# A change to a kernel

A Trainium2 kernel in raw Bass. Each change is traced through the code before it is run; then its result is given, and at the end why.

## The inputs

The reference program's inputs, by name, type and shape:

~~~text
L0_attn_hidden_states: float32 [4, 1024, 512]
L0_attn_Wq: float32 [512, 512]
L0_attn_Wk: float32 [512, 512]
L0_attn_Wv: float32 [512, 512]
L0_attn_Wo: float32 [512, 512]
L0_attn_bank_weights: float32 [16, 4]
L0_attn_memories: float32 [4, 16, 32, 32]
L0_attn_memory_norms: float32 [4, 16, 32]
L0_ffn_w_gate: float32 [512, 2048]
L0_ffn_w_up: float32 [512, 2048]
L0_ffn_w_down: float32 [2048, 512]
L0_c: float32 [4, 512]
L0_wmod: float32 [512, 3072]
~~~

## The kernel

This version passes the check below. Parts that the changes do not touch are left out, as marked.

~~~python
from contextlib import ExitStack
import concourse.bass as bass
from concourse import mybir
F32 = mybir.dt.float32
F32R = mybir.dt.float32r
BF16 = mybir.dt.bfloat16
U16 = mybir.dt.uint16
ALU = mybir.AluOpType
ACT = mybir.ActivationFunctionType
AX_X = mybir.AxisListType.X
P = 128
D = 512
T = 512
S = T // P
SLOTS = 2
K = D // P
B = 4
NB = 4
DH = 32
HG = P // DH
HALF = P // 2
PAIR = 2
J = 4
# ... lines 24 to 28 left out
QUAD = P // DH
SA, CA, GA, SB, CB, GB = range(6)
def adaln_kernel(nc, x, wqT, woT, bank_w, mem_hd, norm_hd, w_gate, w_up, w_down, cT, wmod, out):
    tokens = x.shape[0]
    NT = tokens // T
    TB = NT // B
    hidden = w_gate.shape[1]
    CHUNKS = hidden // CH
    PASSES = CHUNKS // SLOTS
    NT2 = NT * PASSES
    x1_dram = nc.dram_tensor("x1_scratch", (tokens, D), F32, kind="Internal").ap()
    acc_dram = nc.dram_tensor("acc_scratch", (tokens, D), F32, kind="Internal").ap()
    bits_dram = nc.dram_tensor("xn2_bits_scratch", (NT, T, 2 * D), U16, kind="Internal").ap()
    gate_dram = nc.dram_tensor("gates_scratch", (2, B, D), F32, kind="Internal").ap()
    def tiled(dram):
        return dram.rearrange("(t p s) d -> t p s d", p=P, s=S)
    x_t, x1_t, acc_t, out_t = tiled(x), tiled(x1_dram), tiled(acc_dram), tiled(out)
    with ExitStack() as ctx:
        def sem(name):
            return ctx.enter_context(nc.semaphore(name))
# ... lines 49 to 54 stand in the diff
            wq_hi = sba("wq_hi", [P, K, D], F32R)
            wq_lo = sba("wq_lo", [P, K, D], F32R)
            h1_hi = sba("h1_hi", [P, K, T], F32R)
            h1_lo = sba("h1_lo", [P, K, T], F32R)
            xn1 = sba("xn1", [P, S, D])
            h1_full = sba("h1_full", [P, K, T])
            exp_q = sba("exp_q", [P, 2, T])
            x_ring = sba("x_ring", [P, X_RING, S, D])
            sigma = sba("sigma", [P, K, T])
            sigma_hi = sba("sigma_hi", [P, K, T], F32R)
            sigma_lo = sba("sigma_lo", [P, K, T], F32R)
            mem_hi = sba("mem_hi", [P, K, NB * HALF], F32R)
            mem_lo = sba("mem_lo", [P, K, NB * HALF], F32R)
            banks_r0 = sba("banks_r0", [P, K, NB, P])
            with ExitStack() as setup_only:
                wmod_sb = setup_only.enter_context(nc.sbuf_tensor("wmod_sb", [P, 2, K, D], F32))
            banks_r = [banks_r0, sba("banks_r1", [P, K, NB, P])]
            wq_raw = banks_r0[:].rearrange("p a b c -> p a (b c)")
            combT_hi = [sba(f"combT_hi{i}", [P, K, P], F32R) for i in range(2)]
            combT_lo = [sba(f"combT_lo{i}", [P, K, P], F32R) for i in range(2)]
            combined = sba("combined", [P, K, P])
# ... lines 76 to 82 stand in the diff
            ident = sba("ident", [P, P])
            ones = sba("ones", [P, P])
            norm_raw = sba("norm_raw", [P, K, NB])
            norm_bd = sba("norm_bd", [P, K, DH])
            norm_rows = sba("norm_rows", [P, T])
            bank_sb = sba("bank_sb", [P, K * HG, NB])
            bank_red = sba("bank_red", [P, K * HG])
            active_sum = sba("active_sum", [P, NB])
            bank_gate = sba("bank_gate", [P, K, NB, HG])
            inv_norm = sba("inv_norm", [P, S, K, NB * HG])
            cT_sb = sba("cT_sb", [P, K, B])
            silu_c = sba("silu_c", [P, K, DH])
            gates = sba("gates", [P, 2, P])
            gate_sign = sba("gate_sign", [P, 2, P])
            mod_rows = gate_sign
            first_rows = gates
            ln_raw = sba("ln_raw", [P, 2, S, 6])
            ln_mv = sba("ln_mv", [P, 2, S, 2])
            ln_var = sba("ln_var", [P, 2, S])
            ln_sd = sba("ln_sd", [P, 2, S])
            ln_rstd = sba("ln_rstd", [P, 2, S])
            ln_shift = sba("ln_shift", [P, 2, S])
        def sbb(name, shape, dt=F32):
# ... lines 106 to 118 stand in the diff
        h_act = sbb("h_act", [P, SLOTS, J, T])
        h_abs = sbb("h_abs", [P, J, T])
        pair_hi = sbb("pair_hi", [P, 2, T])
        pair_lo = sbb("pair_lo", [P, 2, T])
        first_wins = sbb("first_wins", [P, 2, T], BF16)
        both_of = sbb("both_of", [P, 2, T], BF16)
        one_each = sbb("one_each", [P, 1, T], BF16)
        keep = sbb("keep", [P, J, T], BF16)
        hs_hi = sbb("hs_hi", [P, J, T], F32R)
        hs_lo = sbb("hs_lo", [P, J, T], F32R)
        y = over_x1[:, 0]
# ... lines 130 to 136 stand in the diff
        small_in, norm_in, wq_in, wo_in = map(sem, ("small_in", "norm_in", "wq_in", "wo_in"))
        wmod_in = [sem(f"wmod_in{i}") for i in range(6)]
        x_in = [sem(f"x_in{i}") for i in range(X_RING)]
        gates_out, ga_in, x1_out, bits_out = map(sem, ("gates_out", "ga_in", "x1_out", "bits_out"))
        ident_zero, ident_ready, consts_ready, setup_dve = map(sem, (
            "ident_zero", "ident_ready", "consts_ready", "setup_dve"))
        silu_c_ready, mods_mm, rows_mm, rows_done, gates_mm, active_mm, mods_ready, gates_ready = map(sem, (
            "silu_c_ready", "mods_mm", "rows_mm", "rows_done", "gates_mm", "active_mm", "mods_ready", "gates_ready"))
        gate_sign_done, gate_abs_done, norm_bd_ready = map(sem, ("gate_sign_done", "gate_abs_done", "norm_bd_ready"))
# ... lines 146 to 151 left out
        xn1_done, t1_done, h1_full_done, h1_hi_done, h1_lo_done = map(sem, (
            "xn1_done", "t1_done", "h1_full_done", "h1_hi_done", "h1_lo_done"))
        q_done, exp_done, neg_done, sigma_done, sigma_hi_done, sigma_lo_done = map(sem, (
            "q_done", "exp_done", "neg_done", "sigma_done", "sigma_hi_done", "sigma_lo_done"))
# ... lines 156 to 160 left out
        wo_done, attn_scaled_done, x1_done = map(sem, ("wo_done", "attn_scaled_done", "x1_done"))
        xn2_done, bits_done = map(sem, ("xn2_done", "bits_done"))
        w_in = [sem(f"w_in{i}") for i in range(3 * CHUNKS)]
        w_hi_done, w_lo_dve, w_lo_pool = map(sem, ("w_hi_done", "w_lo_dve", "w_lo_pool"))
        bits_in, bits_joined, h2_done, h2_hi_done, h2_lo_done = map(sem, (
            "bits_in", "bits_joined", "h2_done", "h2_hi_done", "h2_lo_done"))
# ... lines 167 to 171 left out
        block = ctx.enter_context(nc.Block())
        def w_dram(c, m):
            cols = slice(c * CH, (c + 1) * CH)
            if m == 2:
                return w_down[cols, :].rearrange("(p j) d -> p j d", j=J)
            return (w_gate, w_up)[m].rearrange("(k p) i -> p k i", p=P)[:, :, cols]
        def w_stage(c, m):
            return y if (c, m) == (1, 1) else w_raw[:].rearrange("p (a b) -> p a b", b=CH)
        def w_split_views(c, m):
# ... lines 181 to 187 stand in the diff
        RANK = {cm: i for i, cm in enumerate(SPLITS)}
        DVE_SPLITS = 4
        def w_lo_wait(eng, cm):
            if RANK[cm] < DVE_SPLITS:
                eng.wait_ge(w_lo_dve, RANK[cm] + 1)
            else:
                eng.wait_ge(w_lo_pool, RANK[cm] + 1 - DVE_SPLITS)
        LAST_ITEM = 2 * NT2 - 1
        LAST_HALVES = [slice(0, T // 2), slice(T // 2, T)]
# ... lines 197 to 199 left out
        def _(sp):
            with nc.allow_non_contiguous_dma(reason="16-byte rows of small tables"):
                sp.dma_start(cT_sb[:], cT.rearrange("(p k) b -> p k b", k=K)).then_inc(small_in, 16)
                wmod_k = wmod.rearrange("(p k) (i n) -> p i k n", k=K, n=D)
                def load_mod(block_, place_):
                    sp.dma_start(place_, wmod_k[:, block_]).then_inc(wmod_in[block_], 16)
                load_mod(SA, wmod_sb[:, 0])
                sp.dma_start(x_ring[:, place(0)], x_t[0]).then_inc(x_in[place(0)], 16)
                load_mod(CA, wmod_sb[:, 1])
# ... lines 209 to 215 stand in the diff
                sp.wait_ge(rows_mm, QUAD)
                load_mod(GB, wmod_sb[:, 0])
                sp.wait_ge(gate_ready, 1)
                load_mod(SB, xn2[:])
                sp.wait_ge(gates_mm, 2 * QUAD)
                sp.dma_start(x_ring[:, place(2)], x_t[2]).then_inc(x_in[place(2)], 16)
            sp.wait_ge(gates_ready, 1)
            for q in range(QUAD):
                sp.dma_start(gate_dram[:, :, q * P:(q + 1) * P].rearrange("g b d -> b g d"),
                             gates[DH * q:DH * q + B]).then_inc(gates_out, 16)
            sp.wait_ge(gates_out, 16 * QUAD)
            for b in range(B):
# ... lines 228 to 233 stand in the diff
            def store_bits(t):
                sp.wait_ge(bits_done, 4 * t + 4)
                sp.dma_start(bits_dram[t].rearrange("(s p) c -> p s c", p=P), xn2_bits).then_inc(bits_out, 16)
            def load_bits(t2, half, tile=None):
                tile = t2 if tile is None else tile
                sp.dma_start(bitsT.rearrange("p k h n -> p (k h) n"), bits_dram[tile][:, half * D:(half + 1) * D],
                             transpose=True).then_inc(bits_in, 16)
            def load_w(cm):
# ... lines 242 to 249 stand in the diff
                if t + 2 < NT:
                    sp.wait_ge(xn2_done, 4 * t)
# ... lines 252 to 276 stand in the diff
            def store_y(dst, tile, t2):
                sp.wait_ge(y_done, 4 * t2 + 4)
                sp.dma_start(dst[tile], y).then_inc(y_out, 16)
                sp.wait_ge(y_out, 16 * (t2 + 1))
# ... lines 281 to 286 stand in the diff
                sp.wait_ge(bits_joined, 4 * t + 6)
                load_bits(t + 1, 1)
                store_y(acc_t, t - 1, t - 1)
                load_y(x1_t, t)
                sp.wait_ge(bits_joined, 4 * t + 8)
                load_bits(t + 2, 0)
            t = NT - 2
            sp.wait_ge(bits_joined, 4 * t + 6)
            load_bits(t + 1, 1)
# ... lines 296 to 298 left out
            load_bits(NT, 0, tile=0)
            t = NT - 1
            sp.wait_ge(w_lo_pool, 2)
            load_w(SPLITS[6])
            sp.wait_ge(bits_joined, 4 * t + 6)
            load_bits(NT, 1, tile=0)
            sp.wait_ge(w_lo_pool, 3)
            load_w(SPLITS[7])
# ... lines 307 to 309 left out
            load_bits(NT + 1, 0, tile=1)
            for i in (8, 9, 10):
                sp.wait_ge(w_lo_pool, i - DVE_SPLITS)
                load_w(SPLITS[i])
            t = NT
            sp.wait_ge(bits_joined, 4 * t + 6)
            load_bits(t + 1, 1, tile=1)
            sp.wait_ge(w_lo_pool, 11 - DVE_SPLITS)
            load_w(SPLITS[11])
# ... lines 319 to 321 left out
            load_bits(t + 2, 0, tile=2)
            with sp.Fori(NT + 1, NT2 - 2) as t:
                sp.wait_ge(bits_joined, 4 * t + 6)
                load_bits(t + 1, 1, tile=t - NT + 1)
# ... lines 326 to 328 left out
                load_bits(t + 2, 0, tile=t - NT + 2)
            t = NT2 - 2
            sp.wait_ge(bits_joined, 4 * t + 6)
            load_bits(t + 1, 1, tile=t - NT + 1)
# ... lines 333 to 342 left out
        def _(pool):
# ... lines 344 to 347 left out
            def sigma_low(t, first=False):
                if not first:
                    pool.wait_ge(comb_done, 4 * t)
                for g in range(K):
                    pool.wait_ge(sigma_hi_done, 4 * t + g + 1)
                    nc.gpsimd.tensor_tensor(sigma_lo[:, g], sigma[:, g], sigma_hi[:, g].bitcast(F32),
                                            ALU.subtract).then_inc(sigma_lo_done, 1)
                pool.wait_ge(sigma_lo_done, 4 * t + 4)
            def h1_low(t, blocks):
                for k in blocks:
# ... lines 358 to 365 stand in the diff
            def tile(t, first=False, last=False):
                for s in range(S):
                    u = 4 * t + s
                    r = banks_r[s % 2][:].rearrange("p k n c -> p (k n c)").rearrange(
                        "p (b n c) -> p b n c", n=NB, c=HALF)
                    for i in range(2):
                        blocks = slice(i * K, (i + 1) * K)
                        pool.wait_ge(banks_r_done, 4 * u + 2 * i + 2)
                        nc.gpsimd.tensor_tensor(r[:, blocks, 0:2], r[:, blocks, 0:2], r[:, blocks, 2:4],
                                                ALU.add).then_inc(half_sum_done, 1)
                    pool.wait_ge(half_sum_done, 2 * u + 2)
                    if not (first and s == 0):
# ... lines 378 to 385 stand in the diff
                    sigma_low(t + 1)
            pool.wait_ge(wq_in, 16)
            for g in range(K):
                cols = slice(g * P, (g + 1) * P)
                nc.gpsimd.tensor_copy(wq_hi[:, :, cols], wq_raw[:, :, cols]).then_inc(wq_hi_ready, 1)
            sigma_low(0, first=True)
            pool.wait_ge(wo_hi_ready, 1)
            for g in range(K):
                ins = nc.gpsimd.tensor_tensor(wo_lo[:, g], set_up_stage[:, g], wo_hi[:, g].bitcast(F32), ALU.subtract)
# ... lines 395 to 399 left out
            def split_w(cm):
                hi, lo, raw = w_split_views(*cm)
                pool.wait_ge(w_hi_done, RANK[cm] + 1)
                for k in range(K):
                    ins = nc.gpsimd.tensor_tensor(lo[:, k], raw[:, k], hi[:, k].bitcast(F32), ALU.subtract)
                ins.then_inc(w_lo_pool, 1)
            def hs_low(n):
                for j in range(J):
                    pool.wait_ge(hs_hi_done, 4 * n + j + 1)
                    nc.gpsimd.tensor_tensor(hs_lo[:, j], h_abs[:, j], hs_hi[:, j].bitcast(F32),
                                            ALU.subtract).then_inc(hs_lo_done, 1)
            def hs_low_last(half):
                toks = LAST_HALVES[half]
                for j in range(J):
                    pool.wait_ge(hs_hi_done, 4 * (LAST_ITEM + half) + j + 1)
                    nc.gpsimd.tensor_tensor(h2_lo[:, j, toks], h_abs[:, j, toks], h2_hi[:, j, toks].bitcast(F32),
                                            ALU.subtract).then_inc(hs_lo_done, 1)
            def tile_b(t2, last=False):
                hs_low(2 * t2 - 1)
                hs_low(2 * t2)
                if not last:
                    h2_low(t2 + 1)
            split_w(SPLITS[4])
            hs_low(0)
            h2_low(1)
            split_w(SPLITS[5])
# ... lines 426 to 429 left out
            split_w(SPLITS[6])
            hs_low(2 * t2)
            split_w(SPLITS[7])
            h2_low(t2 + 1)
            t2 = NT
            hs_low(2 * t2 - 1)
            split_w(SPLITS[8])
            split_w(SPLITS[9])
            hs_low(2 * t2)
            split_w(SPLITS[10])
            h2_low(t2 + 1)
            split_w(SPLITS[11])
# ... lines 442 to 444 left out
            for half in range(2):
                hs_low_last(half)
        @block.scalar
        def _(act):
# ... lines 449 to 451 left out
            def normalize(t, which, dst, done):
                act.wait_ge(shift_done[which], t + 1)
                for s in range(S):
                    nc.scalar.activation(dst[:, s], x_ring[:, place(t), s], ACT.Identity,
                                         bias=ln_shift[:, which, s:s + 1],
                                         scale=ln_rstd[:, which, s:s + 1]).then_inc(done, 1)
# ... lines 458 to 460 left out
            def h1_split(t, first=False, before_last=lambda: None, part=None):
# ... lines 462 to 468 left out
                def hi(k):
                    act.wait_ge(h1_full_done, 4 * t + k + 1)
                    nc.scalar.activation(h1_hi[:, k], h1_full[:, k], ACT.Copy).then_inc(h1_hi_done, 1)
                if part != 1:
                    full(0)
                    if first:
                        hi(0)
# ... lines 476 to 478 left out
                    if not first:
                        act.wait_ge(q_done, 4 * t)
                        hi(0)
                    hi(1)
                if part != 0:
                    full(2)
                    hi(2)
                    full(3)
                    before_last()
                    hi(3)
            def split_bits(t, blocks):
                for s in blocks:
                    act.wait_ge(xn2_done, 4 * t + s + 1)
                    if s == 0:
                        act.wait_ge(bits_out, 16 * t)
                    words = xn2[:, s].bitcast(U16).rearrange("p (k d h) -> p k h d", k=K, h=2)
                    nc.scalar.activation(xn2_bits[:, s].rearrange("p (k h d) -> p k h d", k=K, h=2), words,
                                         ACT.Copy).then_inc(bits_done, 1)
            def sigma_exp(t, g, first=False):
                act.wait_ge(q_done, 4 * t + g + 1)
                if not (first and g < 2):
                    act.wait_ge(sigma_done, 4 * t + g - 1)
# ... lines 501 to 503 left out
            def sigma_high(t, g):
                act.wait_ge(sigma_done, 4 * t + g + 1)
# ... lines 506 to 527 left out
            normalize(0, 0, xn1, xn1_done)
# ... lines 529 to 532 left out
            def memories_high():
                act.wait_ge(mem_bd_ready, 1)
                nc.scalar.activation(mem_hi[:], xn2[:, :, 0:NB * HALF], ACT.Copy).then_inc(mem_hi_ready, 1)
# ... lines 536 to 545 left out
            def tile(t, first=False, last=False):
                for s in range(S):
# ... lines 548 to 551 left out
                    if s == 0:
                        norm_copy(t)
                        if not last:
                            ln_sqrt(t + 1, 0)
                            normalize(t + 1, 0, xn1, xn1_done)
                    if first and s in (1, 3):
                        copy_row(s // 2)
                    if s == 1:
                        if first or last:
                            transposed()
                        else:
                            h1_split(t + 1, before_last=transposed, part=0)
                        if not first:
                            ln_sqrt(t - 1, 1)
                    if s == 2:
                        if last:
# ... lines 568 to 589 stand in the diff
                if last:
                    h2_rest()
                else:
                    sigma_all(t + 1, between=h2_rest, before_high=lambda: combT_high(4 * t + 3, 1))
            def split_w(cm):
                hi, _, raw = w_split_views(*cm)
                act.wait_ge(w_in[RANK[cm]], 16)
                nc.scalar.activation(hi[:], raw, ACT.Copy).then_inc(w_hi_done, 1)
            def join_h2(t2, tile, k):
                is_first = isinstance(t2, int) and t2 == 0
                bits = bitsT_first[:, k] if is_first else bitsT[:, k % 2]
                if k == 0 and not is_first:
                    act.wait_ge(h2_lo_done, 4 * t2)
                act.wait_ge(bits_in, 32 * t2 + 16 * (k // 2) if not is_first else 16)
                nc.scalar.activation(h2_raw[:, k].bitcast(U16).rearrange("p (n h) -> p h n", h=2), bits,
                                     ACT.Copy).then_inc(bits_joined, 1)
                act.wait_ge(bits_joined, 4 * t2 + k + 1)
# ... lines 607 to 615 stand in the diff
            act.wait_ge(mods_ready, 2)
            with act.Fori(1, NT - 1) as t:
                tile(t)
            tile(NT - 1, last=True)
            combT_high(4 * NT - 1, 1)
            def hs_high(n, first=False):
                if not first:
                    act.wait_ge(down_done, 4 * n)
                for j in range(J):
                    act.wait_ge(kept_done, 4 * n + j + 1)
                    nc.scalar.activation(hs_hi[:, j], h_abs[:, j], ACT.Copy).then_inc(hs_hi_done, 1)
            def hs_high_last(half):
                if half == 0:
                    act.wait_ge(up_done, 8 * NT2)
                toks = LAST_HALVES[half]
                for j in range(J):
                    act.wait_ge(kept_done, 4 * (LAST_ITEM + half) + j + 1)
                    nc.scalar.activation(h2_hi[:, j, toks], h_abs[:, j, toks], ACT.Copy).then_inc(hs_hi_done, 1)
# ... lines 634 to 643 left out
            def item(n, cc, between={}, started=0):
                if started == 0:
                    silu(n, 0)
                for j in range(J):
                    if started <= j + 1 < J:
                        silu(n, j + 1)
                    absolute(n, cc, j)
                    if j in between:
                        between[j]()
            def tile_b(t2, tile=None, last=False):
                def join(k):
                    return lambda: join_h2(t2 + 1, tile, k)
                hs_high(2 * t2 - 1)
                item(2 * t2, 0, {} if last else {0: join(0), 1: join(1)})
                hs_high(2 * t2)
                item(2 * t2 + 1, 1, {} if last else {0: join(2), 1: join(3)})
                if not last:
                    act.wait_ge(up_done, 8 * t2 + 8)
                    h2_high(t2 + 1)
            last_tile = NT - 1
            silu(0, 0, first=True)
# ... lines 665 to 687 stand in the diff
            with act.Fori(1, NT - 1) as t2:
                tile_b(t2, t2 + 1)
            t2 = NT - 1
            hs_high(2 * t2 - 1)
            item(2 * t2, 0, {0: lambda: join_h2(NT, 0, 0), 1: lambda: join_h2(NT, 0, 1)})
            act.wait_ge(up_done, 8 * t2 + 4)
            split_w(SPLITS[6])
            hs_high(2 * t2)
            item(2 * t2 + 1, 1, {0: lambda: split_w(SPLITS[7]), 1: lambda: join_h2(NT, 0, 2),
                                 2: lambda: join_h2(NT, 0, 3)})
            act.wait_ge(up_done, 8 * t2 + 8)
            h2_high(t2 + 1)
            t2 = NT
            hs_high(2 * t2 - 1)
            item(2 * t2, 0, {0: lambda: split_w(SPLITS[8]), 1: lambda: join_h2(NT + 1, 1, 0),
                             2: lambda: split_w(SPLITS[9]), 3: lambda: join_h2(NT + 1, 1, 1)})
            hs_high(2 * t2)
            item(2 * t2 + 1, 1, {0: lambda: split_w(SPLITS[10]), 1: lambda: join_h2(NT + 1, 1, 2),
                                 2: lambda: join_h2(NT + 1, 1, 3)})
            act.wait_ge(up_done, 8 * t2 + 8)
            h2_high(t2 + 1)
            act.wait_ge(down_done, 4 * (2 * t2))
            split_w(SPLITS[11])
# ... lines 711 to 713 left out
            for half in range(2):
                hs_high_last(half)
        @block.vector
        def _(dve):
# ... lines 718 to 738 left out
            def h1_low(t, k):
                dve.wait_ge(h1_hi_done, 4 * t + k + 1)
                nc.vector.tensor_tensor(h1_lo[:, k], h1_full[:, k], h1_hi[:, k].bitcast(F32),
                                        ALU.subtract).then_inc(h1_lo_done, 1)
            def sigma_of(t, g):
                dve.wait_ge(exp_done, 4 * t + g + 1)
                nc.vector.scalar_tensor_tensor(out=sigma[:, g], in0=bank[g][:], scalar=0.0, in1=exp_q[:, g % 2],
                                               op0=ALU.max, op1=ALU.add).then_inc(sigma_done, 1)
            nc.vector.memset(silu_c[:], 0.0)
            nc.vector.memset(ones[:], 1.0).then_inc(consts_ready, 1)
            nc.vector.memset(xn2[:], 0.0)
# ... lines 750 to 760 left out
            def wq_low(g):
                cols = slice(g * P, (g + 1) * P)
                dve.wait_ge(wq_hi_ready, g + 1)
                nc.vector.tensor_tensor(wq_lo[:, :, cols], wq_raw[:, :, cols], wq_hi[:, :, cols].bitcast(F32),
                                        ALU.subtract).then_inc(wq_lo_ready, 1)
# ... lines 766 to 770 left out
            dve.wait_ge(norm_in, 48)
            link(nc.vector.tensor_reduce(bank_red[:], bank_sb[:], AX_X, ALU.max))
            nc.vector.tensor_tensor(bank_sb[:], bank_sb[:], bank_red[:].unsqueeze(2).broadcast_to([P, K * HG, NB]),
                                    ALU.subtract).then_inc(bank_shifted, 1)
# ... lines 775 to 777 left out
            mem_bd = xn2[:, :, 0:NB * HALF].rearrange("p k (n h e) -> p k n h e", n=NB, h=PAIR)
            norm_cols = norm_bd[:, :, 0:NB * HG].rearrange("p k (b n h) -> p k b n h", b=PAIR, n=NB)
            gate_cols = bank_gate[:].rearrange("p k n h -> p (k n h)").rearrange(
                "p (b n h) -> p b n h", n=NB, h=PAIR)
            for hh in range(HG):
                rows = slice(DH * hh, DH * hh + DH)
# ... lines 784 to 792 left out
            link(nc.vector.tensor_tensor(bank_sb[:], bank_sb[:],
                                         bank_red[:].unsqueeze(2).broadcast_to([P, K * HG, NB]), ALU.mult))
            dve.wait_ge(active_mm, 1)
            link(nc.vector.tensor_reduce(active_sum[:],
                                         bank[5][:, 0:K * NB].rearrange("p (k n) -> p n k", k=K), AX_X, ALU.add))
            link(nc.vector.tensor_scalar(active_sum[:], active_sum[:], NORM_EPS, None, ALU.is_ge))
            by_head = gate_cols.rearrange("p b n h -> p b h n")
            for h in range(PAIR):
                ins = nc.vector.tensor_tensor(by_head[:, :, h], bank_sb[:, h::PAIR],
                                              active_sum[:].unsqueeze(1).broadcast_to([P, PAIR * K, NB]), ALU.mult)
            link(ins)
            sigma_of(0, 0)
            for hh in range(HG):
                rows = slice(DH * hh, DH * hh + DH)
                pair, h = hh // PAIR, hh % PAIR
                gated = gate_cols[rows, pair::PAIR, :, h].unsqueeze(3).broadcast_to([DH, K, NB, DH])
                ins = nc.vector.tensor_tensor(mem_bd[rows, :, :, h, :], mem_raw[rows], gated, ALU.mult)
# ... lines 810 to 816 left out
            nc.vector.tensor_tensor(mem_lo[:], xn2[:, :, 0:NB * HALF], mem_hi[:].bitcast(F32),
                                    ALU.subtract).then_inc(gate_ready, 1)
            sigma_of(0, 3)
            for i in range(2):
                dve.wait_ge(gates_mm, QUAD * (i + 1))
                nc.vector.tensor_scalar(gate_sign[:, i], bank[4 + i][:, 0:P], 0.0, 0.5, ALU.is_ge,
                                        ALU.subtract).then_inc(gate_sign_done, 1)
# ... lines 824 to 832 left out
            def late_stats(tp, sp_, u):
                dve.wait_ge(x1_done, u + 1)
                ln_stats(tp, 1, sp_, bn2_done)
            def attn_rest(tp, sp_, u, between=lambda: None, stats=True):
# ... lines 837 to 844 left out
                nc.vector.tensor_tensor(xs, o[:], xs, ALU.add).then_inc(x1_done, 1)
                if stats:
                    late_stats(tp, sp_, u)
            def combT_low(u, par):
                dve.wait_ge(combT_hi_done, u + 1)
                nc.vector.tensor_tensor(combT_lo[par][:].rearrange("p k n -> p (k n)"), bank[4 + par][:],
                                        combT_hi[par][:].rearrange("p k n -> p (k n)").bitcast(F32),
                                        ALU.subtract).then_inc(combT_lo_done, 1)
            def split_w_low(cm):
                hi, lo, raw = w_split_views(*cm)
                dve.wait_ge(w_hi_done, RANK[cm] + 1)
                nc.vector.tensor_tensor(lo[:], raw, hi[:].bitcast(F32), ALU.subtract).then_inc(w_lo_dve, 1)
            def invert_norms(t, part):
# ... lines 858 to 862 left out
                found = bank[6][:].rearrange("p (s g c) -> p s g c", s=S, g=K)[:, subs, :, 0:NB * HG]
# ... lines 864 to 866 left out
            def scale_banks(u, s, first=False):
# ... lines 868 to 870 left out
                scaled = banks_r[s % 2][:].rearrange("p k n c -> p (k n c)").rearrange(
                    "p (g i b a e) -> p g i b a e", g=2, i=2, b=PAIR, e=DH)
                r = inv_norm[:, u % S].rearrange("p (g i) (b a) -> p g i b a", g=2, b=PAIR)
                for g in range(K):
                    dve.wait_ge(banks_done, 4 * u + g + 1)
                    nc.vector.tensor_tensor(
                        scaled[:, g // 2, :, g % 2],
                        bank[g][:].rearrange("p (i a e) -> p i a e", i=2, e=DH),
                        r[:, g // 2, :, g % 2].unsqueeze(3).broadcast_to([P, 2, NB * PAIR, DH]),
                        ALU.mult).then_inc(banks_r_done, 1)
            def tile(t, x_wait=None, first=False, last=False):
# ... lines 882 to 911 left out
                    next_scalars()
                    scale_banks(u, 0)
                invert_norms(t, 1)
                if first:
                    next_scalars()
                scale_banks(u + 1, 1, first)
                if first:
                    combT_low(u, 0)
# ... lines 920 to 927 stand in the diff
                scale_banks(u + 2, 0, first)
                if not first:
                    ln_scalars(t - 1, 1)
                if first:
# ... lines 932 to 943 stand in the diff
            def hidden_act(n, cc, j):
                dve.wait_ge(silu_done, 4 * n + j + 1)
                dve.wait_ge(up_done, 4 * n + j + 1)
                nc.vector.tensor_tensor(h_act[:, cc, j], bank[2 * (j % 2) + 1][:], silu_g[:, j % 2],
                                        ALU.mult).then_inc(h_done, 1)
            MASK_STEPS = 10
            def sparsify(n, cc, between=lambda: None, toks=slice(0, T), half=0):
                tl = toks.stop - toks.start
                def step(ins):
                    ins.then_inc(mask_step, 1)
                def done(i):
                    dve.wait_ge(mask_step, MASK_STEPS * (n + half) + i)
                even, odd = h_abs[:, 0:J:2, toks], h_abs[:, 1:J:2, toks]
# ... lines 957 to 971 left out
                step(nc.vector.tensor_tensor(kept[:, 0:J:2], both, firsts, ALU.add))
# ... lines 973 to 975 left out
                for j in range(J):
# ... lines 977 to 986 left out
            def tile_b(t2, last=False):
                for cc in range(SLOTS):
                    n = 2 * t2 + cc
                    for j in range(J):
# ... lines 991 to 993 left out
                    if last and cc == 1:
                        for half in range(2):
                            sparsify(n, cc, toks=LAST_HALVES[half], half=half)
                    else:
                        sparsify(n, cc)
            split_w_low(SPLITS[1])
# ... lines 1000 to 1008 left out
            split_w_low(SPLITS[2])
            hidden_act(0, 0, 2)
            split_w_low(SPLITS[3])
            hidden_act(0, 0, 3)
            sparsify(0, 0, between=lambda: hidden_act(1, 1, 0))
            for j in range(1, J):
# ... lines 1015 to 1021 left out
        def _(pe):
# ... lines 1023 to 1026 left out
            def mod_row(block_, staged, to, done):
                pe.wait_ge(wmod_in[block_], 16)
                for k in range(K):
                    for q in range(QUAD):
                        ins = nc.tensor.matmul(to[DH * q:DH * (q + 1), 0:P], silu_c[:, k],
# ... lines 1032 to 1051 left out
            def q_block(t, g, first=False):
                if not first:
                    pe.wait_ge(banks_r_done, 4 * (4 * t - 1) + g + 1)
                for k in range(K):
                    if g == 0:
                        pe.wait_ge(h1_lo_done, 4 * t + k + 1)
# ... lines 1058 to 1060 left out
            def norm_products(t):
                for g in range(K):
                    nc.tensor.matmul(bank[7][DH * g:DH * (g + 1), :], norm_bd[:, g], sigma[:, g],
# ... lines 1064 to 1069 left out
            def banks_of(t, s, between=lambda: None):
                u = 4 * t + s
                toks = slice(s * P, (s + 1) * P)
                for two in range(2):
# ... lines 1074 to 1077 left out
                    for i in range(2):
                        g = 2 * two + i
                        cols = slice(i * T // 2, (i + 1) * T // 2)
# ... lines 1081 to 1090 left out
            def comb_transpose(u, par, first=False):
                pe.wait_ge(comb_done, u + 1)
                if not first:
                    pe.wait_ge(x1_done, u - 1)
                for g in range(K):
                    ins = nc.tensor.transpose(bank[4 + par][:, g * P:(g + 1) * P], combined[:, g], ident[:])
                ins.then_inc(combT_done, 1)
            def wo_product(u, par, blocks=range(K)):
                if blocks[0] == 0:
                    pe.wait_ge(combT_lo_done, u + 1)
                for g in blocks:
                    ins = mm3(bank[4 + par][:], (combT_hi[par][:, g], combT_lo[par][:, g]),
                              (wo_hi[:, g], wo_lo[:, g]), g == 0, g == K - 1)
                if blocks[-1] == K - 1:
# ... lines 1105 to 1114 left out
            for g in range(K):
                pe.wait_ge(wq_lo_ready, g + 1)
                q_block(0, g, first=True)
                if g == 0:
                    pe.wait_ge(norm_in, 48)
                    nc.tensor.matmul(bank[5][:, 0:K * NB], ones[:], norm_raw[:].rearrange("p k n -> p (k n)"),
# ... lines 1121 to 1124 left out
            def tile(t, first=False, last=False):
# ... lines 1126 to 1128 left out
                pe.wait_ge(sigma_done, 4 * t + 4)
# ... lines 1130 to 1133 left out
                if first:
                    mod_row(SB, xn2, bank[7], rows_mm)
# ... lines 1136 to 1154 left out
                wo_product(u, 0, blocks=(0, 1))
# ... lines 1156 to 1158 left out
                wo_product(u, 0, blocks=(2, 3))
# ... lines 1160 to 1179 left out
            def gate_or_up(t2, cc, chunk, j, m, first=False):
                n = 2 * t2 + cc
                hi, lo = (gate_w, up_w)[m][cc]
# ... lines 1183 to 1186 left out
                for k in range(K):
                    if cc == 0 and j == 0 and m == 0:
                        pe.wait_ge(h2_lo_done, 4 * t2 + k + 1)
                    ins = mm3(bank[2 * (j % 2) + m][:], (hi[:, k, j], lo[:, k, j]),
                              (h2_hi[:, k], h2_lo[:, k]), k == 0, k == K - 1)
                ins.then_inc((gate_done, up_done)[m], 1)
            def gate_up(t2, cc, chunk):
                for j in range(J):
# ... lines 1195 to 1200 left out
            def down(t2, cc, chunk, first=False, last=False):
                n = 2 * t2 + cc
                hi, lo = (h2_hi, h2_lo) if last else (hs_hi, hs_lo)
                w_lo_wait(pe, (chunk, 2))
                if cc == 0 and first:
                    pe.wait_ge(x1_done, 4 * NT)
                elif cc == 0:
                    pe.wait_ge(y_done, 4 * t2)
                for s in range(S):
                    for j in range(J):
# ... lines 1211 to 1215 left out
                        ins = mm3(bank[4 + s][:], (hi[:, j, cols], lo[:, j, cols]),
                                  (down_w[cc][0][:, j], down_w[cc][1][:, j]),
                                  cc == 0 and j == 0, cc == SLOTS - 1 and j == J - 1)
# ... lines 1219 to 1242 left out
_INS = ["x", "wqT", "woT", "bank_w", "mem_hd", "norm_hd", "w_gate", "w_up", "w_down", "cT", "wmod"]
def kernel(**inputs):
# ... lines 1245 to 1248 left out
    a = {n: _np.asarray(v) for n, v in inputs.items()}
    x = a["L0_attn_hidden_states"]
    b, s, d = x.shape
    mem, norm = a["L0_attn_memories"], a["L0_attn_memory_norms"]
    nb, h, dh, _ = mem.shape
    laid = {
        "x": x.reshape(b * s, d),
        "wqT": a["L0_attn_Wq"].T,
        "woT": a["L0_attn_Wo"].T,
# ... lines 1258 to 1265 stand in the diff
    }
    nc = _bacc.Bacc("TRN2", target_bir_lowering=False, num_devices=1)
    arrays, args = {}, []
    for name in _INS:
        v = _np.ascontiguousarray(laid[name])
        arrays[f"in_{name}_dram"] = v
        args.append(nc.dram_tensor(f"in_{name}_dram", v.shape, _mybir.dt.from_np(v.dtype), kind="ExternalInput").ap())
    out = nc.dram_tensor("out_dram", (b * s, d), _mybir.dt.float32, kind="ExternalOutput").ap()
    adaln_kernel(nc, *args, out)
    r = _run(nc, [arrays], core_ids=[0])
    return r.results[0]["out_dram"].reshape(b, s, d)
~~~

## The check

Each version is built for the chip and then run in the instruction-level simulator with its race detector on. The run must end, and the outputs must be finite and agree with the reference within bounds. A version can fail by a data race, a semaphore race, a deadlock, NaN or inf, wrong values, a read of memory that it has not written, or a refusal by the build. The simulator fills memory that was never written with NaN and refuses most reads of bytes that still belong to an earlier tile.

## Change 1, to the kernel above

~~~diff
--- before.py
+++ after.py
@@ -49,6 +49,8 @@
         bank = [ctx.enter_context(nc.psum_tensor(f"bank{i}", [P, 512], F32)) for i in range(8)]
         w_raw = ctx.enter_context(nc.sbuf_tensor("w_raw", [P, K * CH], F32))
         mods = ctx.enter_context(nc.sbuf_tensor("mods", [P, 4, K, B], F32))
+        gate_w, up_w, down_w = [None] * SLOTS, [None] * SLOTS, [None] * SLOTS
+        gate_w[0] = [ctx.enter_context(nc.sbuf_tensor(f"gate_w0_{half}", [P, K, J, P], F32R)) for half in ("hi", "lo")]
         with ExitStack() as phase_a:
             def sba(name, shape, dt=F32):
                 return phase_a.enter_context(nc.sbuf_tensor(name, shape, dt))
@@ -76,7 +78,7 @@
             wo_hi = sba("wo_hi", [P, K, D], F32R)
             wo_lo = sba("wo_lo", [P, K, D], F32R)
             ga_all = sba("ga_all", [P, B, D])
-            mem_raw = sba("mem_raw", [P, K, NB, DH])
+            mem_raw = combined[:].rearrange("p k (n e) -> p k n e", n=NB)
             xn2 = sba("xn2", [P, S, D])
             set_up_stage = sba("set_up_stage", [P, S, D])
             xn2_bits = set_up_stage[:].bitcast(U16)
@@ -106,13 +108,12 @@
             return ctx.enter_context(nc.sbuf_tensor(name, shape, dt))
         def in_halves(name, shape):
             return [sbb(f"{name}_hi", shape, F32R), sbb(f"{name}_lo", shape, F32R)]
-        gate_w, up_w, down_w = [None] * SLOTS, [None] * SLOTS, [None] * SLOTS
-        gate_w[0] = in_halves("gate_w0", [P, K, J, P])
         up_w[0] = in_halves("up_w0", [P, K, J, P])
+        gate_w[1] = in_halves("gate_w1", [P, K, J, P])
         h2_raw = sbb("h2_raw", [P, K, T])
-        h2_hi = sbb("h2_hi", [P, K, T], F32R)
         with ExitStack() as first_tile:
             bitsT_first = first_tile.enter_context(nc.sbuf_tensor("bitsT_first", [P, K, 2, T], U16))
+        h2_hi = sbb("h2_hi", [P, K, T], F32R)
         h2_lo = sbb("h2_lo", [P, K, T], F32R)
         silu_g = sbb("silu_g", [P, 2, T])
         over_x1 = sbb("over_x1", [P, 2, S, D])
@@ -130,7 +131,6 @@
         over_x1_rest = over_x1[:, 1]
         gb_row = over_x1_rest[:, 0]
         bitsT = over_x1_rest[:, 1:3].bitcast(U16).rearrange("p k (h n) -> p k h n", h=2)
-        gate_w[1] = in_halves("gate_w1", [P, K, J, P])
         up_w[1] = in_halves("up_w1", [P, K, J, P])
         down_w[0] = in_halves("down_w0", [P, J, D])
         down_w[1] = in_halves("down_w1", [P, J, D])
@@ -181,7 +181,7 @@
             hi, lo = (gate_w, up_w, down_w)[m][c % SLOTS]
             raw = w_stage(c, m)
             if m < 2:
-                raw = raw.rearrange("q k (p j) -> q k j p", j=J)
+                raw = raw.rearrange("q k (j p) -> q k j p", j=J)
             return hi, lo, raw
         SPLITS = [(0, 0), (0, 1), (1, 0), (1, 1), (0, 2), (1, 2),
                   (2, 0), (2, 1), (3, 0), (3, 1), (2, 2), (3, 2)]
@@ -209,7 +209,7 @@
                 sp.dma_start(wq_raw, wqT.rearrange("(k p) n -> p k n", p=P)).then_inc(wq_in, 16)
                 sp.dma_start(bank_sb[:], bank_w.partition_broadcast(P)).then_inc(norm_in, 16)
                 sp.dma_start(norm_raw[:], norm_hd.rearrange("(k p) n -> p k n", p=P)).then_inc(norm_in, 16)
-                sp.dma_start(mem_raw[:], mem_hd.rearrange("(k p) n e -> p k n e", p=P)).then_inc(norm_in, 16)
+                sp.dma_start(mem_raw, mem_hd.rearrange("(k p) n e -> p k n e", p=P)).then_inc(norm_in, 16)
                 load_mod(GA, x_ring[:, place(2)])
                 sp.dma_start(set_up_stage[:], woT.rearrange("(k p) n -> p k n", p=P)).then_inc(wo_in, 16)
                 sp.dma_start(x_ring[:, place(1)], x_t[1]).then_inc(x_in[place(1)], 16)
@@ -228,6 +228,7 @@
                 sp.dma_start(ga_all[:, b], gate_dram[0, b].partition_broadcast(P)).then_inc(ga_in, 16)
             sp.wait_ge(wa_lo, 1)
             load_mod(CB, set_up_stage[:])
+            sp.dma_start(w_stage(0, 0), w_dram(0, 0)).then_inc(w_in[RANK[0, 0]], 16)
             def store_x1(t):
                 sp.wait_ge(x1_done, 4 * t + 4)
                 sp.dma_start(x1_t[t], x_ring[:, place(t)]).then_inc(x1_out, 16)
@@ -242,8 +243,7 @@
                 sp.dma_start(w_stage(*cm), w_dram(*cm)).then_inc(w_in[RANK[cm]], 16)
             for t in range(1, NT):
                 if t == NT - 1:
-                    sp.wait_ge(sigma_done, 4 * NT)
-                    sp.wait_ge(x1_out, 16 * (t - 1))
+                    sp.wait_ge(h1_lo_done, 4 * NT)
                     sp.dma_start(bitsT_first[:].rearrange("p k h n -> p (k h) n"), bits_dram[0],
                                  transpose=True).then_inc(bits_in, 16)
                 store_x1(t - 1)
@@ -252,25 +252,23 @@
                     sp.wait_ge(x1_out, 16 * t)
                     sp.dma_start(x_ring[:, place(t + 2)], x_t[t + 2]).then_inc(x_in[place(t + 2)], 16)
                 if t == 1:
-                    load_w((0, 0))
-                if t == NT - 1:
                     sp.wait_ge(w_lo_dve, 1)
                     load_w((0, 1))
+                if t == NT - 1:
                     sp.wait_ge(xn2_done, 4 * t)
                     sp.wait_ge(x1_out, 16 * t)
                     load_w((1, 1))
+                    sp.wait_ge(w_lo_dve, 2)
+                    load_w((1, 0))
                 store_bits(t - 1)
-            sp.wait_ge(w_lo_dve, 2)
-            load_w((1, 0))
             store_x1(NT - 1)
+            sp.wait_ge(xn2_done, 4 * NT)
+            sp.wait_ge(x1_out, 16 * NT)
+            load_bits(1, 0)
             store_bits(NT - 1)
             sp.wait_ge(w_lo_dve, 3)
             load_w((0, 2))
-            sp.wait_ge(w_lo_pool, 1)
-            load_w((1, 2))
             sp.wait_ge(w_lo_dve, 4)
-            sp.wait_ge(x1_out, 16 * NT)
-            load_bits(1, 0)
             def load_y(src, tile):
                 sp.dma_start(y, src[tile]).then_inc(y_in, 16)
                 sp.dma_start(gb_row, gate_dram[1, tile // TB].partition_broadcast(P)).then_inc(y_in, 16)
@@ -281,6 +279,8 @@
             load_y(x1_t, 0)
             sp.wait_ge(bits_joined, 6)
             load_bits(1, 1)
+            sp.wait_ge(w_lo_pool, 1)
+            load_w((1, 2))
             sp.wait_ge(bits_joined, 8)
             load_bits(2, 0)
             with sp.Fori(1, NT - 2) as t:
@@ -358,8 +358,8 @@
                     pool.wait_ge(h1_hi_done, 4 * t + k + 1)
                     nc.gpsimd.tensor_tensor(h1_lo[:, k], h1_full[:, k], h1_hi[:, k].bitcast(F32),
                                             ALU.subtract).then_inc(h1_lo_done, 1)
-            def h2_low(t2):
-                for k in range(K):
+            def h2_low(t2, blocks=range(K)):
+                for k in blocks:
                     pool.wait_ge(h2_hi_done, 4 * t2 + k + 1)
                     nc.gpsimd.tensor_tensor(h2_lo[:, k], h2_raw[:, k], h2_hi[:, k].bitcast(F32),
                                             ALU.subtract).then_inc(h2_lo_done, 1)
@@ -378,8 +378,8 @@
                         pool.wait_ge(combT_done, u)
                     nc.gpsimd.tensor_tensor(combined[:].rearrange("p k (b c) -> p (k b) c", c=HALF), r[:, :, 0], r[:, :, 1],
                                             ALU.add).then_inc(comb_done, 1)
-                    if last and s == 1:
-                        h2_low(0)
+                    if last and s < 2:
+                        h2_low(0, (s,))
                     if not last and s in (1, 2):
                         h1_low(t + 1, (2 * s - 2, 2 * s - 1))
                 if not last:
@@ -568,22 +568,26 @@
                             transposed()
                         else:
                             h1_split(t + 1, before_last=transposed, part=None if first else 1)
-                        if not first:
+                        if not first and not last:
                             normalize(t - 1, 1, xn2, xn2_done)
                     if s == 3:
-                        if not first:
+                        if not first and not last:
                             split_bits(t - 1, (0, 1))
                         transposed()
+                        if last:
+                            split_bits(t - 1, (0, 1))
                     if last and s == 0:
+                        for k in (0, 1):
+                            join_h2(0, 0, k)
+                            h2_high(0, (k,))
+                        split_w(SPLITS[1])
+                    if last and s in (1, 2):
+                        join_h2(0, 0, s + 1)
+                        h2_high(0, (s + 1,))
+                    if last and s == 2:
+                        normalize(t - 1, 1, xn2, xn2_done)
+                    if first and s == 3:
                         split_w(SPLITS[0])
-                        join_h2(0, 0, 0)
-                        join_h2(0, 0, 1)
-                    if last and s == 1:
-                        join_h2(0, 0, 2)
-                        join_h2(0, 0, 3)
-                        h2_high(0)
-                    if last and s == 2:
-                        split_w(SPLITS[1])
                 def h2_rest():
                     if not first:
                         split_bits(t - 1, (2, 3))
@@ -607,9 +611,9 @@
                 b = tile // TB
                 nc.scalar.activation(h2_raw[:, k], h2_raw[:, k], ACT.Identity, bias=mods[:, 2, k, bass.ds(b, 1)],
                                      scale=mods[:, 3, k, bass.ds(b, 1)]).then_inc(h2_done, 1)
-            def h2_high(t2):
-                act.wait_ge(h2_done, 4 * t2 + 4)
-                for k in range(K):
+            def h2_high(t2, blocks=range(K)):
+                for k in blocks:
+                    act.wait_ge(h2_done, 4 * t2 + k + 1)
                     nc.scalar.activation(h2_hi[:, k], h2_raw[:, k], ACT.Copy).then_inc(h2_hi_done, 1)
             tile(0, first=True)
             act.wait_ge(wa_lo, 1)
@@ -665,23 +669,25 @@
             ln_sqrt(last_tile, 1)
             silu(0, 1, first=True)
             normalize(last_tile, 1, xn2, xn2_done)
-            act.wait_ge(x1_done, 4 * NT)
             split_w(SPLITS[2])
             absolute(0, 0, 0, first=True)
             split_bits(last_tile, (0, 1))
             silu(0, 2)
             absolute(0, 0, 1, first=True)
             split_bits(last_tile, (2, 3))
+            act.wait_ge(x1_done, 4 * NT)
             split_w(SPLITS[3])
             silu(0, 3)
             absolute(0, 0, 2, first=True)
             absolute(0, 0, 3, first=True)
             act.wait_ge(bits_out, 16 * NT)
             split_w(SPLITS[4])
+            join_h2(1, 1, 0)
+            join_h2(1, 1, 1)
             silu(1, 0)
             silu(1, 1)
             hs_high(0, first=True)
-            item(1, 1, {j: lambda j=j: join_h2(1, 1, j) for j in range(J)}, started=2)
+            item(1, 1, {0: lambda: join_h2(1, 1, 2), 1: lambda: join_h2(1, 1, 3)}, started=2)
             act.wait_ge(up_done, 8)
             h2_high(1)
             split_w(SPLITS[5])
@@ -920,8 +926,6 @@
                 else:
                     attn_rest(t - 1, 3, u - 1, between=lambda: combT_low(u, 0))
                     dve.wait_ge(bn2_done, 4 * t)
-                if last:
-                    split_w_low(SPLITS[0])
                 if not first:
                     ln_aggregate(t - 1, 1, ag2_done)
                     ln_variance(1)
@@ -932,12 +936,19 @@
                     dve.wait_ge(ga_in, 16 * B)
                 attn_rest(t, 0, u, between=lambda: combT_low(u + 1, 1), stats=False)
                 scale_banks(u + 3, 1, first)
+                if last:
+                    dve.wait_ge(h2_lo_done, 2)
+                    for k in (2, 3):
+                        dve.wait_ge(h2_hi_done, k + 1)
+                        nc.vector.tensor_tensor(h2_lo[:, k], h2_raw[:, k], h2_hi[:, k].bitcast(F32),
+                                                ALU.subtract).then_inc(h2_lo_done, 1)
                 late_stats(t, 0, u)
                 attn_rest(t, 1, u + 1, between=lambda: combT_low(u + 2, 0))
                 if first:
                     dve.wait_ge(mods_mm, 2)
                     nc.vector.tensor_copy(mods[:, 2], mm2[:, 0])
                     nc.vector.tensor_scalar(mods[:, 3], mm2[:, 1], 1.0, None, ALU.add).then_inc(mods_ready, 1)
+                    split_w_low(SPLITS[0])
             for t in range(NT):
                 tile(t, lambda: dve.wait_ge(x_in[place(t + 1)], 16 * ((t + 1) // X_RING + 1)),
                      first=t == 0, last=t == NT - 1)
@@ -1258,8 +1269,8 @@
         "bank_w": a["L0_attn_bank_weights"],
         "mem_hd": mem.transpose(1, 2, 0, 3).reshape(h * dh, nb, dh),
         "norm_hd": norm.transpose(1, 2, 0).reshape(h * dh, nb),
-        "w_gate": a["L0_ffn_w_gate"],
-        "w_up": a["L0_ffn_w_up"],
+        "w_gate": a["L0_ffn_w_gate"].reshape(d, -1, P, J).transpose(0, 1, 3, 2).reshape(d, -1),
+        "w_up": a["L0_ffn_w_up"].reshape(d, -1, P, J).transpose(0, 1, 3, 2).reshape(d, -1),
         "w_down": a["L0_ffn_w_down"],
         "cT": a["L0_c"].T,
         "wmod": a["L0_wmod"],
~~~

### Trace

1. Inventory of the diff.
- `gate_w[0]` moves ahead of `phase_a`.
- `mem_raw` becomes a view of `combined`.
- `gate_w[1]` moves behind `up_w[0]`, and `bitsT_first` now shares its place with `h2_hi`.
- The weight columns become `(j p)`, with a matching host transpose.
- w(0,0), w(0,1) and w(1,0) load earlier. (1,2) loads later.
- The wait before the `bitsT_first` DMA becomes `h1_lo_done >= 4*NT`. `sigma_done` and `x1_out >= 16*(NT-1-1)` leave.
- `load_bits(1, 0)` moves up, behind `xn2_done` and `x1_out`.
- The h2 split goes block by block: Pool takes k=0,1 and DVE takes k=2,3.
- ACT reorders joins, splits, normalize and `x1_done`. `split_w_low(SPLITS[0])` moves to tile 0.

2. Layout in KiB from the start of `phase_a`. `[P,K,512]` in fp32 is 8 KiB. Phase A: wq_hi 0, wq_lo 8, h1_hi 16, h1_lo 24, xn1 32, h1_full 40, exp_q 48-52, x_ring 52-76. X_RING is not printed, but the reload of place(t+2) waits for tile t-1 to be stored, so the period is 3. Then sigma 76, sigma_hi 84, sigma_lo 92, mem_hi/lo 100-108, banks_r0 108, banks_r1 116-124, combT 124-132, combined 132-134, wo_hi 134, wo_lo 142, ga_all 150, xn2 158, set_up_stage 166-174. The small tables from `ident` to `ln_shift` sum to 8272 B.

3. Does it fit? 8192 + 256 + 16384 = 24832 bytes precede phase A. 24832 + 178176 + 8272 = 211280. The Trainium skill's SBUF page leaves about 208 KiB usable, so about 1,500 bytes remain. Phase B: up_w0 0-16, gate_w1 16-32, h2_raw 32-40, h2_hi 40-48, h2_lo 48-56, silu_g 56-60, over_x1 60-76, h_act 76-92, h_abs to 100, pair to 108, masks to 117, hs to 133, up_w1 to 149, down_w to 181. That gives 24832 + 185344 = 210176. Both fit.

4. Does the weight permutation agree? Host column c*512 + j*128 + p now holds original c*512 + p*4 + j, and the view `(j p)` fetches exactly that. `w_down` keeps `(p j)`. The values agree.

5. Does `mem_raw` in `combined` collide? `wmod_sb` ends at 132, so the setup stage stays clear. Pool first writes `combined` after `banks_r_done`, whose chain goes through the memories built from mem_raw. The view is also clear of `banks_r0`, which serves as wq_raw.

6. Is h1_full free when `bitsT_first` lands at 40-48? Its readers are the hi copy and the low subtraction. `h1_lo_done` at 4*NT means all low blocks are done, and each waited for its hi. Free. `h2_raw` lies over xn1, whose transposes for tile NT-1 came before h1_full. Also free.

7. Does h2_hi overwrite bits not yet joined? Block k of each is 2 KiB at 40+2k. ACT runs join 0, hi 0, join 1, hi 1, then 2 and 3 later. `join_h2` waits on `bits_joined`, so block k has been read before `h2_hi[:, k]` is written.

8. Counts of `h2_lo_done`. Pool gives 1 at s=0 and 2 at s=1. DVE waits `h2_lo_done >= 2`, then `h2_hi_done >= 3` and `>= 4`, and raises to 3 and 4. PE's k+1 waits therefore name the right blocks. ACT reaches join 3 at s=2, before its s=3 work; the body of `transposed` is left out. The printed waits show no cycle.

9. Splits. w(0,0) goes to `gate_w[0]`, outside both phases, from w_raw. up_w0 overwrites wq in the last tile, after `q_done` for NT-1 was consumed. (1,0) overwrites h1_hi/lo, dead by then. (1,1) goes to 133-149 over wo, behind `act.wait_ge(x1_done, 4 * NT)`. SP's new `wait_ge(w_lo_dve, 2)` stands before `store_bits(NT-2)`. DVE's second split follows its tiles and needs only w(0,1), already loaded, while ACT wants `bits_out` at 16*(NT-1) only later. Early joins of tile 1 need bits_in 32, which the moved `load_bits(1, 0)` gives. No hang appears.

10. Now the removed waits. h2_lo 48-56 lies over exp_q (k=0,1) and over the first half of ring place 0 (k=2,3). For exp_q: PE waits `sigma_done, 4 * t + 4` before the norm products, and Pool's s=0 combination depends on banks scaled from them. DVE's last read of exp_q is therefore complete when Pool writes k=0,1. That half of the old wait is replaced by a chain.

11. Which tile sits in place 0? In the passing version bitsT_first was at 48-56 too, behind `x1_out >= 16*(NT-2)`, which covers tiles 0..NT-3. Place 0 must hold one of the last three tiles, so that wait fits only NT-3. The y stage in place 1, waiting for tile NT-2, agrees. The definition of `place` is left out.

12. Is the store of tile NT-3 finished before h2_lo k=2,3 is written? SP at t=NT-2 runs `store_x1(NT-3)`, reading place 0, with no x1_out wait. Its last x1_out wait, at t=NT-3, was for 16*(NT-3), tiles up to NT-4. At t=NT-1 SP waits h1_lo_done, issues `bitsT_first`, then `store_x1(NT-2)`. The next x1_out wait, 16*(NT-1), gates `load_w((1, 1))`, first consumed by the later `split_w(SPLITS[3])`.

13. Could another chain carry it? DVE's write waits on h2_lo_done and h2_hi_done, which reach back to `bits_in >= 16`. That DMA follows the store on SP's queue, but the skill's DMA page says completion is not FIFO per issuing engine, so it proves nothing about the store's reads. The ACT waits on bits_out concern `store_bits`. w(0,1) was loaded at t=1. x_in for tile NT-1 implies only x1_out 16*(NT-3). No printed wait orders the DMA read of place 0, s=0,1 before DVE writes 52-56. `silu_g` at 56-60 has lost the same cover against s=2,3.

14. Weighing. Space, permutation, h2 counts and the aliases in combined and h2_hi hold. The lost `x1_out` wait leaves the x1 store of tile NT-3 reading bytes that DVE overwrites in the last tile. In time the store is likely long finished, so values would stay right, but a detector that goes by ordering should report it. Doubt remains over left-out DVE lines and over how the detector treats one queue. The forecast is a data race.

Verdict before the run: it fails with a data race (chance of passing: 35 in 100).

### Result

The version passed the check. It also gave the right result on a Trainium2 chip.

## Why change 1 passed

A near version failed with a data race:

~~~text
RaceCondition: Single-core race (core 0)
WRITE(over_x1) without proper synchronization with prior op READ(x_ring) which is Activation instruction #330, but this WRITE is only synchronized with Activation instructions through #326. The current op is SDMA packets on HWDGE queue of SP (qSPDynamicHW) engines 0,1,2,3,4,5,6,7,8,9,10,11,12,13,14,15 (#48 on engine 0).
Prior Instruction I-1255 : ACT Activation out=[dt.float32@xn2_set+512:[[2048, 128], [1, 512]]] in=[dt.float32@x_ring_set+4608:[[6144, 128], [1, 512]], dt.float32@ln_shift_set+5:[[8, 128], [1, 1]], dt.float32@ln_rstd_set+5:[[8, 128], [1, 1]], 0] func=ActivationFunctionType.Identity  update:S[xn2_done]++1
[cut]
~~~

From that version to this one:

~~~diff
--- before.py
+++ after.py
@@ -263,4 +263,5 @@
                 store_bits(t - 1)
             store_x1(NT - 1)
+            sp.wait_ge(xn2_done, 4 * NT)
             sp.wait_ge(x1_out, 16 * NT)
             load_bits(1, 0)
~~~

The riskiest place is the early `load_bits(1, 0)`. `bitsT` is `over_x1_rest[:, 1:3]`, 70-74 KiB in the trace's layout, over s=1 and s=2 of x_ring place 2 (68-76). The message confirms that place: offset 4608 is 9 blocks of 512, so place 2, s=1, and `ln_shift_set+5` is which=1, s=1.

That ACT read is in `normalize(last_tile, 1, xn2, xn2_done)`. The near version had only `sp.wait_ge(x1_out, 16 * NT)`. This shows that the x1 store has finished; the store waits for `x1_done`, not for ACT's normalization. So SP was synchronized through Activation #326, while the read is #330. The added `sp.wait_ge(xn2_done, 4 * NT)` needs all four normalizations of the last tile, and each raises `xn2_done` on completion.

Before the change the load stood behind `sp.wait_ge(w_lo_dve, 4)`. The fourth DVE split needs `w_hi_done` from ACT's `split_w(SPLITS[3])`, queued after that normalize. The load also stood behind `store_bits(NT - 1)`, whose wait for `bits_done` at 4*NT comes after all four normalizations. The move lost both covers.

The rule, from the code and the message: a DMA that reuses bytes must be ordered after every reader of them: after a compute reader by a wait or an explicit drain, and after the store, here, by the `x1_out` wait. The chip run gave the right result. The near version on a chip: not run.

The trace in hindsight. Steps 12 and 13 built the forecast on `store_x1(NT-3)` against `h2_lo`. Step 13 took "not FIFO per issuing engine" to mean that a later DMA proves nothing about earlier reads. The DMA page warns of a later DMA on fewer engines. It also says that, within one queue of one SDMA engine, a completed later descriptor means that the earlier one has finished reading. The store spans 128 partitions, so 16 engines. `bitsT_first` follows it on SP, and its full `bits_in` count precedes join, `h2_hi_done` and DVE's write of k=2,3. That likely closes the suspicion, and the same chain covers `silu_g`. The passing version shows no such race.

Step 9 closed the moved `load_bits(1, 0)` on its count of 32 and never asked which bytes `bitsT` covers. The printed `over_x1_rest[:, 1:3]` and `x_ring` would have shown ACT as a second reader, and `xn2_done` as the line that closes it.

To carry over. When a DMA load moves ahead of a wait, list every reader of its destination bytes under their older name, and find a wait or another ordering for each. For an earlier DMA read on the same queue, compare the engines of both DMAs before calling it unordered.
